# A change to a kernel

A Trainium2 kernel in Tile. Each change is traced through the code before it is run; then its result is given, and at the end why.

## The inputs

The reference program's inputs, by name, type and shape:

~~~text
x: float32 [6250, 128]
src: int32 [100000]
dst: int32 [100000]
edge_type_32: int32 [100000]
node_type_16: int32 [6250]
L0_gnn_Wk: float32 [2, 16, 128, 128]
L0_gnn_Wq: float32 [2, 16, 128, 128]
L0_gnn_Wv: float32 [2, 16, 128, 128]
L0_gnn_Wa: float32 [2, 16, 128, 128]
L0_gnn_Watt: float32 [2, 8, 32, 16, 16]
L0_gnn_Wmsg: float32 [2, 8, 32, 16, 16]
L0_gnn_pri: float32 [2, 8, 32]
L0_gnn_skip: float32 [2, 16]
L0_gnn_ln_g: float32 [2, 128]
L0_gnn_ln_b: float32 [2, 128]
L0_gnn_ff_w: float32 [128, 128]
L0_gnn_ff_b: float32 [128]
~~~

## The kernel

This version passes the check below. Parts that the changes do not touch are left out, as marked.

~~~python
from contextlib import ExitStack
import concourse.bass as bass
import concourse.tile as tile
from concourse import mybir
from concourse.bass import ds
from concourse.masks import make_identity
from concourse._compat import with_exitstack
F32 = mybir.dt.float32
BF16 = mybir.dt.bfloat16
I32 = mybir.dt.int32
U32 = mybir.dt.uint32
AF = mybir.ActivationFunctionType
ALU = mybir.AluOpType
AX = mybir.AxisListType
PSUM = bass.MemoryType.PSUM
DRAM = bass.MemoryType.DRAM
P = 128
J = 17
BIG = 1.0e30
LN_EPS = 1e-5
# ... lines 21 to 27 stand in the diff
OWN_SLOTS = (25, 21, 19, 18, 17, 16, 15, 15, 14, 12, 11)
MIXED_SLOTS = (42, 20, 16, 14, 9)
OWN, REST = 26, 2
AHEAD = 4
def windows_of_types(n, pad, types, width):
    import math
    gone = P * (1.0 - (1.0 - 1.0 / types) ** (n // P))
    low, high = [0], [0]
    for t in range(1, types):
        share = t / types
        mean = pad + n * share - gone * min(t, AHEAD)
        dev = math.sqrt(n * share * (1 - share))
        low.append(max(0, int((mean - 5.0 * dev) // P) * P))
        high.append(int(mean + 5.0 * dev) + 1)
    assert n / types + pad + 5.0 * math.sqrt(n / types) <= width
    left = n + pad - AHEAD * (gone - 5.0 * math.sqrt(P / 4.0) / 2.0)
    return low, high, -(-int(left) // P)
@with_exitstack
def kernel_body(
    ctx: ExitStack,
    tc: tile.TileContext,
    x: bass.AP,
    src: bass.AP,
    dst: bass.AP,
    etype: bass.AP,
    ntype: bass.AP,
    Wk: bass.AP,
    Wq: bass.AP,
    Wv: bass.AP,
    Wa: bass.AP,
    Watt: bass.AP,
    Wmsg: bass.AP,
    pri: bass.AP,
    skip: bass.AP,
    ln_g: bass.AP,
    ln_b: bass.AP,
    ff_w: bass.AP,
    ff_b: bass.AP,
    out: bass.AP,
):
    nc = tc.nc
    N, D = out.shape
    NP = x.shape[0]
    NT = NP // P
    EC = src.shape[1]
    NCH = EC // J
    L, TY, _, _ = Wk.shape
    _, H, RT, HS, _ = Watt.shape
    HP = H // 2
    TG = RT // 16
    TC = TY // NC
    LOW = bins_of_degrees(P * EC / N)
    CB, MB = len(OWN_SLOTS), len(MIXED_SLOTS)
    KB = list(OWN_SLOTS) * NC + list(MIXED_SLOTS)
    NB = len(KB)
    MIXED0 = NC * CB * P
    NR = NB * P
    TOP = NC * CB
    GB = [OWN + REST if b == TOP else KB[b] for b in range(NB)]
    KO = [sum(GB[:b]) for b in range(NB)]
    KS = sum(GB)
    NO = [sum(KB[:b]) for b in range(NB)]
    RK = (KB[TOP] - OWN) // REST
    assert KB[TOP] == OWN + RK * REST and RK * REST * H <= P and REST == 2
    PAD = P * EC + P
    STB0 = 4
    NEAR = 64
    assert D == P and H * HS == D and H == 8 and HS == 16 and EC % J == 0 and NP > N and L == 2
    assert max(KB) * H + P <= 512 and max(KB) <= P and min(KB) >= CH and NR >= NP and NB <= P and TY == NC * TC
    WIN = SB * P
    LO, HI, NS = windows_of_types(N, NP - N, TY, WIN)
    assert NS <= NT
    WC = max(HI[t] - LO[t] for t in range(TY)) + WIN
    WB = -(-WC // P)
    assert AHEAD <= SB and AHEAD <= TY and WC >= SB * P
    keep = ctx.enter_context(tc.tile_pool(name="keep", bufs=1))
    wts = ctx.enter_context(tc.tile_pool(name="wts", bufs=1))
    dram = ctx.enter_context(tc.tile_pool(name="dram", bufs=1, space=DRAM))
    tabs = [dram.tile([NP * RT, 2 * D], F32, name=f"tab{l}") for l in range(L)]
    kvs = dram.tile([PAD, 1], I32, name="kvs")
# ... lines 108 to 145 left out
    assert 2 * RT <= P and H * HS * HS == 2 * RT * 2 * HS
# ... lines 147 to 185 left out
    def superblocks_of_slots(many):
        def cuts(n, k):
# ... lines 188 to 191 left out
            for first in range(1, min(SB, n) + 1):
                for rest in cuts(n - first, k - 1):
                    yield (first, *rest)
        def sums(cut):
            at = [sum(cut[:j]) for j in range(len(cut))]
            return [(i0, k) for i0, k in zip(at, cut)]
        return min((sums(cut) for cut in cuts(len(many), -(-len(many) // SB))),
                   key=lambda of: max(sum(many[i0:i0 + k]) for i0, k in of))
# ... lines 200 to 206 left out
    class Held:
        def __init__(self, engine):
            self.engine = engine
        def __getattr__(self, name):
            issue = getattr(self.engine, name)
            def held(*args, **kwargs):
# ... lines 213 to 216 left out
            return held
# ... lines 218 to 222 left out
    on = On()
# ... lines 224 to 234 left out
    def linear_steps(pool, types, ntb, hT, n, outs):
        types = list(types)
        some = 2 if len(types) > TC else TC
        for t0 in range(0, len(types), some):
            xms = list(masked(pool, types[t0:t0 + some], ntb, hT, n))
# ... lines 240 to 246 left out
    def linear_of(pool, nps, types, ntb, hT, n, w):
        types = list(types)
        some, ps = 2 if len(types) > TC else TC, None
        for t0 in range(0, len(types), some):
            xms = list(masked(pool, types[t0:t0 + some], ntb, hT, n))
# ... lines 252 to 265 left out
    def table_block(pool, ps_pool, kT, vT, i, share, bufs, store, w=1, take=None, third=None):
# ... lines 267 to 269 left out
            st = take() if take else pool.tile([P, 16, 2 * D], F32, name="st", bufs=bufs)
# ... lines 271 to 329 left out
    tp = prep.enter_context(tc.tile_pool(name="tp", bufs=2))
# ... lines 331 to 353 left out
    above = pp.tile([P, P], F32, name="above")
    nc.vector.tensor_scalar(above, colf, rowf, None, op0=ALU.is_gt)
# ... lines 356 to 398 left out
    c_pss = [tnb.tile([P, SB * P], F32, name="tb") for _ in range(2)]
    b_pss = [tnb.tile([P, SB * P], F32, name="tb") for _ in range(2)]
# ... lines 401 to 404 left out
    by_e = turned([tnb.tile([P, SB * P], F32, name="tb") for _ in range(2)])
    pair_i = pp.tile([P, 1], I32, name="pair_i")
    takes = []
    def take():
        takes.append(takes.pop(0))
        return takes[-1]
    tables0 = []
    def put0(st, rows_of_piece):
# ... lines 413 to 419 left out
        tables0.append(put)
    def ahead_linears(hT, kT, vT, e0, e1):
        sl = slice(e0 * P, e1 * P)
        tr = tnb.tile([P, SB * P], F32, name="tb")
# ... lines 424 to 428 left out
            ps = tnb.tile([P, SB * P], F32, name="tb")
# ... lines 430 to 452 left out
    for i in range(2):
        takes.append(tp.tile([P, 16, 2 * D], F32, name="st", bufs=STB0))
    takes.append(wqa.rearrange("p a t d -> p (a t d)").rearrange("p (t c) -> p t c", t=16))
# ... lines 456 to 482 left out
    assert nowhere * P >= NP
# ... lines 484 to 486 left out
    cuts = [NT * c // 3 for c in range(4)]
    assert cuts[1] <= cuts[3] - cuts[2]
    for c0, i0 in enumerate(cuts[:3]):
        sl = slice(i0, cuts[c0 + 1])
        k = step = sl.stop - sl.start
        at1 = wide + (c0 % 2) * (cuts[3] - cuts[2]) * (P + 2 * NS)
        at2 = at1 + step * P
        row1 = sort_w[:, at1:at2].rearrange("p (i c) -> p i c", i=step)
        col1 = sort_w[:, at2:at2 + step * 2 * NS].rearrange("p (i a c) -> p i a c", i=step, a=2)
# ... lines 496 to 519 left out
    def fetch(t):
# ... lines 521 to 527 left out
        fetched.append(xg)
# ... lines 529 to 562 left out
    for l in range(L):
# ... lines 564 to 566 left out
        sks.append(sk)
# ... lines 568 to 584 left out
    def ordered(got, deg):
# ... lines 586 to 591 left out
        nc.tensor.matmul(pre_ps, above, deg, start=True, stop=True)
# ... lines 593 to 597 left out
        got.append((deg, ptr))
        yield
    sorted_first = []
    def degrees_any(got):
# ... lines 602 to 610 left out
        for c in range(NCH):
# ... lines 612 to 620 left out
            for j in range(J):
                sorted_first.append(
# ... lines 623 to 626 left out
    def degrees(got):
# ... lines 628 to 638 left out
        at = sums[:, 3 * NEAR:5 * NEAR].rearrange("p (a c) -> p a c", a=2)
# ... lines 640 to 657 left out
        def counts(c0):
# ... lines 659 to 672 left out
            counted.append((c0, ol, ov))
# ... lines 674 to 714 left out
            same = pp.tile([P, P], F32, name="same")
# ... lines 716 to 751 left out
    with tc.manual_schedule(engines={mybir.EngineType.Pool, *engines}):
        def rank_order():
# ... lines 754 to 789 left out
            many, upto, placed, limits = (sums[:, i] for i in range(4))
            def classes(of):
                return of.rearrange("p (c j) -> p c j", c=NC)
            nc.vector.tensor_copy(many, row_ps)
            for c in range(NC):
                nc.vector.tensor_tensor_scan(classes(upto)[:, c], classes(many)[:, c], caps, 0.0,
# ... lines 796 to 814 left out
            nc.vector.tensor_tensor(past.rearrange("p j c -> p c j"), classes(many),
# ... lines 816 to 888 left out
            for n, (i0, k) in enumerate(superblocks(NT)):
# ... lines 890 to 905 left out
                told.append((i0, k, ol, ov))
# ... lines 907 to 922 left out
            some = pp.tile([P, NB], I32, name="some")
# ... lines 924 to 934 left out
            for i0, k in superblocks(NB):
# ... lines 936 to 955 left out
                stored.append((rows(xrd, i0, k), xr[:, :k]))
# ... lines 957 to 964 left out
        def limits_of(meta, full, rest_at):
# ... lines 966 to 968 left out
            many = pp.tile([P, 1], I32, name="many_rows")
            nc.vector.tensor_scalar(many, past[:, 0:1], float(REST - 1), None, op0=ALU.add)
            nc.vector.tensor_single_scalar(many, many, REST.bit_length() - 1,
                                           op=ALU.arith_shift_right)
            nc.vector.tensor_copy(past[:, 1:2], many)
# ... lines 974 to 1001 left out
            rest_at.append(at)
# ... lines 1003 to 1042 left out
        held = {}
        def first0(got):
            n = spans(0)[1]
            assert HI[0] == 0 and HI[1] <= WIN == n * P
# ... lines 1047 to 1049 left out
            held.update(enumerate((hT, kT, vT)))
            got.append((kT, vT))
            for i0, k in ((0, 1), (1, n - 1)):
                sl = slice(i0 * P, (i0 + k) * P)
                tr = tnb.tile([P, SB * P], F32, name="tb")
# ... lines 1055 to 1062 left out
                    ps = tnb.tile([P, SB * P], F32, name="tb")
# ... lines 1064 to 1070 left out
        def linears0(got, t):
# ... lines 1072 to 1075 left out
            at = nc.values_load(shift_t[0:1, t:t + 1], engines=engines, min_val=0,
                                max_val=HI[t] - LO[t],
                                skip_runtime_bounds_check_because="held between 0 and the most")
# ... lines 1079 to 1086 left out
            for to, of, end in ((hT, held[0], old * P), (kT, held[1], HI[t]),
                                (vT, held[2], HI[t])):
# ... lines 1089 to 1092 left out
                tr = tnb.tile([P, SB * P], F32, name="tb")
# ... lines 1094 to 1101 left out
                ps = tnb.tile([P, SB * P], F32, name="tb")
# ... lines 1103 to 1109 left out
            held.clear()
            held.update(enumerate((hT, kT, vT)))
            got.append((kT, vT))
# ... lines 1113 to 1141 left out
    def arm(fast):
# ... lines 1143 to 1146 left out
        outs_put, results = [], []
        STB = 3 if fast else 2
        ep = ctx2.enter_context(tc.tile_pool(name="ep", bufs=2))
        npl = ctx2.enter_context(tc.tile_pool(name="npl", bufs=1))
# ... lines 1151 to 1153 left out
        turn, held = [0], None
        if fast:
            hold_ps = ctx2.enter_context(tc.tile_pool(name="hold", bufs=1, space=PSUM))
            held = hold_ps.tile([P, 2, SB * P], F32, name="held")
            assert max(OWN, *KB[:TOP], *KB[TOP + 1:]) * H <= 2 * D
        tps = ctx2.enter_context(tc.tile_pool(name="tps", bufs=2 if fast else 3, space=PSUM))
        sbs = []
        if fast:
# ... lines 1162 to 1172 left out
            assert len(mixed) < NC
# ... lines 1174 to 1183 left out
            by = npl.tile([NB, SB, P], BF16, name="by")
# ... lines 1185 to 1196 left out
            hr = npl.tile([P, SB, D], F32, name="hr", bufs=3 if fast else 1)
# ... lines 1198 to 1206 left out
        def queries0(got, i0, k, types):
# ... lines 1208 to 1217 left out
            q = ep.tile([P, SB, D], F32, name="q")
            yield from q_rows(ps, k, q[:, :k])
            got.append((q, ntb, (hr, None)))
        def queries1(got, i0, k, types):
            hq = ep.tile([P, SB, 3, D], F32, name="hq", tag="st", bufs=STB)
            nc.sync.dma_start(hq[:, :k].rearrange("p i a d -> p i (a d)"), rows(hqx, i0, k))
            ntb = yield from types_made(i0, k)
            got.append((hq[:, :, 1], ntb, (hq[:, :, 0], hq[:, :, 2])))
            yield
        def edges(l):
            queries = queries1 if l else queries0
            got, work, pieces, idle = [], [], [], [0.0]
            for _ in queries(got, *sbs[0]):
                pass
            def spread(work, gen, steps, slots):
                work.append([gen, steps / slots, 0.0])
            def tick(n):
                if late and not pieces:
                    idle[0] += 4 / PIECE * n
                    while idle[0] >= 1.0:
                        idle[0] -= 1.0
                        later()
                for of in (work, pieces):
                    if of:
                        w = of[0]
                        w[2] += w[1] * n
                        while w[2] >= 1.0:
                            w[2] -= 1.0
                            if next(w[0], of) is of:
                                of.pop(0)
                                break
            def rush(of, gen):
                while any(w[0] is gen for w in of):
                    for _ in of.pop(0)[0]:
                        pass
            def leave():
                for r in results:
                    r[0] -= 1
                if results and results[0][0] <= 0:
                    put_out(*results.pop(0)[1])
            def slots(s):
                return sum(GB[b] for b in range(sbs[s][0], sbs[s][0] + sbs[s][1]))
            def query(s, i):
                at = (2 + turn[0] % 2) * D
                turn[0] += 1
                nc.scalar.copy(held[:, 1, at:at + D], got[s][0][:, i, :])
                return held[:, 1, at:at + D]
            def moved(by, what, to):
                n = what.shape[1]
                ps = tps.tile([P, 2, SB * P], F32, name="tb")[:, 0, :n]
                nc.tensor.matmul(ps, by, what, start=True, stop=True)
                nc.scalar.copy(to, ps)
            def finished(s, i, chunks, kvt, a, sums, den):
                i0, k, _ = sbs[s]
                K = KB[i0 + i]
                av = a[:, :K, :]
                rest = None
                if i0 + i == TOP:
                    rest, chunks = kvt[-1], chunks[:-1]
                    moved(node_of, rest[:, 3, :RK * REST * H],
                          a[:, OWN:K, :].rearrange("p k h -> p (k h)"))
                    yield
                on.vector.tensor_tensor(
                    av, av, neg[:, NO[i0 + i]:NO[i0 + i] + K].unsqueeze(2)
                    .to_broadcast([P, K, H]), op=ALU.add)
                yield
                m = ep.tile([P, H], F32, name="m")
                on.vector.tensor_reduce(m, av.rearrange("p k h -> p h k"), axis=AX.X, op=ALU.max)
                yield
                on.vector.tensor_tensor(av, av, m.unsqueeze(1).to_broadcast([P, K, H]),
                                        op=ALU.subtract)
                yield
                w = av
                if rest is None:
                    w = held[:, 1, :K * H].rearrange("p (k h) -> p k h", h=H)
                on.scalar.activation(w, av, AF.Exp)
                if rest is not None:
                    moved(rows_of, a[:, OWN:K, :].rearrange("p k h -> p (k h)"),
                          rest[:, 3, :RK * REST * H])
                yield
# ... lines 1298 to 1304 stand in the diff
                        j0, j1 = chunks[j]
                        v = kvt[j][:, :j1 - j0, D:]
                        parts = [(v, v, j0)] if j else [
                            (acc, v[:, :wide], j0), (v[:, wide:], v[:, wide:], j0 + wide)]
                        for to, of, at in parts:
                            c = of.shape[1]
                            if c == 0:
                                continue
                            on.vector.tensor_tensor(
                                to.rearrange("p k (h d) -> p k h d", h=H),
                                of.rearrange("p k (h d) -> p k h d", h=H),
                                w[:, at:at + c, :].unsqueeze(3).to_broadcast([P, c, H, HS]),
                                op=ALU.mult)
                    if j:
                        j0, j1 = chunks[j - 1]
                        for c0 in range(0 if j > 1 else wide, j1 - j0, wide):
                            c = min(wide, j1 - j0 - c0)
                            on.vector.tensor_tensor(acc[:, :c], kvt[j - 1][:, c0:c0 + c, D:],
                                                    acc[:, :c], op=ALU.add)
                    yield
                if rest is not None:
                    wk = rest[:, 3, :RK * REST * H].rearrange("p (r c) -> p r c", r=RK)
                    on.vector.tensor_tensor(
                        wk, wk, nth.unsqueeze(2).to_broadcast([P, RK, REST * H]), op=ALU.mult)
                    wr = rest[:, 3, D:D + REST * H]
                    on.vector.tensor_reduce(wr, wk.rearrange("p r c -> p c r"), axis=AX.X,
                                            op=ALU.add)
                    yield
                    v = rest[:, :REST, D:].rearrange("p k (h d) -> p k h d", h=H)
                    on.vector.tensor_tensor(
                        v, v, wr.rearrange("p (k h) -> p k h", h=H).unsqueeze(3)
                        .to_broadcast([P, REST, H, HS]), op=ALU.mult)
                    on.vector.tensor_tensor(rest[:, 2, D:], rest[:, 0, D:], rest[:, 1, D:],
                                            op=ALU.add)
                    moved(node_of, rest[:, 2, D:], rest[:, 2, :D])
                    yield
                on.vector.tensor_reduce(sums[:, i, :], acc.rearrange("p k c -> p c k"),
                                        axis=AX.X, op=ALU.add)
                if rest is not None:
                    on.vector.tensor_tensor(sums[:, i, :], sums[:, i, :], rest[:, 2, :D],
                                            op=ALU.add)
                if i == k - 1:
                    spread(work, nodes(l, *sbs[s], sums, den, *got[s][1:], lambda gen: table(s, gen)),
                           (42 if l else 33) + (0 if len(sbs[s][2]) == TC else 13 if l else 41),
                           room(s))
            def asking(s):
                if l == 0 and mixed(s + 1):
                    return 26
                return 0.5 * GB[sbs[s][0]]
            def room(s):
                then = min(s + 1, len(sbs) - 1)
                if l or mixed(s):
                    return slots(then) - 0.5 * GB[sbs[then][0]]
                if s + 2 >= len(sbs):
                    return 0.75 * (slots(then) - 0.5 * GB[sbs[then][0]])
                return slots(then) - max(18, asking(then)) + 8
            def mixed(s):
                return l == 0 and s < len(sbs) and len(sbs[s][2]) > TC
            tables = {}
            def pace(s):
                return max(PIECE, 0.9 * slots(s + 2) / (TG * sbs[s][1]))
            def table(s, gen):
                if gen is None:
                    if s - 2 in tables:
                        rush(pieces, tables[s - 2])
                else:
                    tables[s] = gen
                    spread(pieces, gen, 4, PIECE - 1 if s + 4 >= len(sbs) else pace(s))
            before = iter(())
            q = query(0, 0)
            for s, (i0, k, types) in enumerate(sbs):
                asked = None
                if s + 1 < len(sbs):
                    asked = queries(got, *sbs[s + 1])
                    spread(work, asked, 24 if mixed(s + 1) else 11 if l == 0 else 8, asking(s))
                sums = ep.tile([P, SB, D], F32, name="sums")
                den = ep.tile([P, SB, H], F32, name="den")
                for i in range(k):
                    b = i0 + i
# ... lines 1384 to 1390 stand in the diff
                    then = []
                    def step(end=False):
                        if next(before, then) is then and not then:
                            if i + 1 < k:
                                then.append(query(s, i + 1))
                            elif asked and (end or work == [] or all(w[0] is not asked
                                                                     for w in work)):
                                rush(work, asked)
# ... lines 1399 to 1405 stand in the diff
                            get = nc.gpsimd.indirect_dma_start(
                                out=kv[:, j - j0, :], out_offset=None, in_=tabs[l][:],
                                in_offset=bass.IndirectOffsetOnAxis(ap=ell[:, at:at + 1], axis=0))
                            if l == 1:
                                for put in puts:
                                    tc.add_manual_dep(
                                        get.ins, put.ins.name,
                                        mybir.DependencyInfo(mybir.DependencyClass.Sync,
                                                             mybir.DependencyReason.DATA),
                                        reason="rows of the table")
                                puts.clear()
                        kk = kv[:, :c, :D]
                        rest = b == TOP and j0 == OWN
                        if rest:
                            moved(rows_of, got[s][0][:, i, :], kv[:, 2, :D])
                        of = kv[:, 2, :D] if rest else q
# ... lines 1422 to 1427 stand in the diff
                        nc.vector.tensor_reduce(to, kk.rearrange("p k (h d) -> p k h d", h=H),
                                                axis=AX.X, op=ALU.add)
                        if rest:
                            nc.vector.tensor_tensor(
                                kv[:, 3, :RK * c * H].rearrange("p (r c) -> p r c", r=RK),
# ... lines 1433 to 1438 stand in the diff
                        tick(c / 3)
                        leave()
                    for _ in before:
                        pass
                    if not then:
                        step(end=True)
                    before = finished(s, i, chunks, kvt, a, sums, den)
                    q = then[0] if then else None
            for _ in before:
                pass
            while results:
                put_out(*results.pop(0)[1])
            while work or pieces or late:
                if late and not pieces:
                    later()
                for of in (work, pieces, pieces, pieces):
                    if of and next(of[0][0], of) is of:
                        of.pop(0)
            while results:
                put_out(*results.pop(0)[1])
        def normalized(acc, den, i0, k):
            rd = ep.tile([P, SB, H], F32, name="rd")
            on.vector.reciprocal(rd[:, :k], den[:, :k])
            yield
            on.vector.tensor_tensor(
                rd[:, :k], rd[:, :k],
                nonempty[:, i0:i0 + k].unsqueeze(2).to_broadcast([P, k, H]), op=ALU.mult)
            yield
            hag = ep.tile([P, SB, D], F32, name="hag", bufs=1)
            on.vector.tensor_tensor(
                hag[:, :k].rearrange("p i (h d) -> p (i h) d", h=H),
                acc[:, :k].rearrange("p i (h d) -> p (i h) d", h=H),
                rd[:, :k].rearrange("p i h -> p (i h)").unsqueeze(2).to_broadcast([P, k * H, HS]),
                op=ALU.mult)
            return hag
        def rstd_of(mv, k):
            rs = npl.tile([P, SB], F32, name="rs")
            on.scalar.activation(rs[:, :k], mv[:, :k, 1], AF.Ln, bias=eps)
            v = npl.tile([P, SB], F32, name="v")
            on.vector.tensor_scalar(v[:, :k], mv[:, :k, 1], LN_EPS, -0.5, op0=ALU.add, op1=ALU.mult)
            yield
            on.scalar.activation(rs[:, :k], rs[:, :k], AF.Exp, scale=-0.5)
            yield
            t = npl.tile([P, SB], F32, name="t")
            on.vector.tensor_tensor(t[:, :k], rs[:, :k], rs[:, :k], op=ALU.mult)
            yield
            on.vector.tensor_tensor(t[:, :k], t[:, :k], v[:, :k], op=ALU.mult)
            yield
            on.vector.scalar_tensor_tensor(rs[:, :k], t[:, :k], 1.5, rs[:, :k],
                                           op0=ALU.add, op1=ALU.mult)
            yield
            return rs
        def stats(mv, what, k):
            bn = npl.tile([P, SB, 6], F32, name="bn")
            for i in range(k):
                on.vector.bn_stats(bn[:, i], what(i))
            yield
            for i in range(k):
                on.vector.bn_aggr(mv[:, i, :], bn[:, i])
            yield
        def nodes(l, i0, k, types, sums, den, ntb, hr, table):
            n = k * P
            hr, xr = hr
            last = l == L - 1
            final = fast and i0 == sbs[-1][0]
            hag = yield from normalized(sums, den, i0, k)
            yield
            hT = transposed(nps, lambda i: hag[:, i, :], k)
            yield
            y = yield from linear_of(npl, nps, types, ntb, hT, n, wa)
            yield
            th = npl.tile([P, SB * P], F32, name="th")
            on.scalar.activation(th[:, :n], y[:, :n], AF.Tanh, scale=0.5)
            hb = npl.tile([P, SB, D], F32, name="hb")
            for i in range(k):
                on.scalar.activation(hb[:, i, :], hr[:, i, :], AF.Copy,
                                     scale=beta[:, l, i0 + i:i0 + i + 1])
            yield
            on.vector.scalar_tensor_tensor(th[:, :n], th[:, :n], 1.0, y[:, :n],
                                           op0=ALU.add, op1=ALU.mult)
# ... lines 1519 to 1536 left out
                on.vector.scalar_tensor_tensor(hs[:, i, :], hs[:, i, :], rs[:, i:i + 1], bt[:, l],
                                               op0=ALU.mult, op1=ALU.add)
            yield
            hT = transposed(nps, lambda i: hs[:, i, :], k)
            if last and xr is None:
                xr = old_rows(xrd, i0, k)
            yield
            if not last:
                if fast and i0 == sbs[0][0]:
                    ps = tps.tile([P, 2, SB * P], F32, name="tb")
                    spread_edge_weights(turned([ps[:, i] for i in range(2)]))
                if fast and len(types) > TC:
                    h2 = npl.tile([P, SB * P], F32, name="h2", tag="hb")
                    on.scalar.copy(h2[:, :n], hT[:, :n])
                    yield
                    table(None)
                    outs = []
                    for js in ((0, 1), (2,)):
                        outs += [nps.tile([P, SB * P], F32, name="nb") for _ in js]
                        for t0 in range(0, TY, 2):
                            xms = list(masked(npl, types[t0:t0 + 2], ntb, h2, n))
                            yield
                            for t, xm in xms:
                                for j in js:
                                    on.tensor.matmul(outs[j][:, :n], wkqv[:, j, t, :], xm[:, :n],
                                                     start=(t == 0), stop=(t == TY - 1))
                            yield
                        for j in js[:2 - js[0]]:
                            to = npl.tile([P, SB * P], F32, name=f"kvT{j}", bufs=2)
                            on.scalar.copy(to[:, :n], outs[j][:, :n])
                            outs[j] = to
                elif fast:
                    xms = list(masked(npl, types, ntb, hT, n))
                    yield
                    table(None)
                    outs = []
                    for j in range(3):
                        ps = nps.tile([P, SB * P], F32, name="nb")
                        outs.append(ps)
                        for t, xm in xms:
                            on.tensor.matmul(ps[:, :n], wkqv[:, j, t, :], xm[:, :n],
                                             start=(t == types[0]), stop=(t == types[-1]))
                            if t % 2:
                                yield
                        if j < 2:
                            to = npl.tile([P, SB * P], F32, name=f"kvT{j}", bufs=2)
                            on.scalar.copy(to[:, :n], ps[:, :n])
                            outs[j] = to
                        if j == 1 and final:
                            table(pieces_of(i0, k, outs[0], outs[1], True))
                else:
                    outs = [nps.tile([P, SB * P], F32, name="nb") for _ in range(3)]
                    typed_linear(npl, types, ntb, hT, n, [(outs[j], wkqv[:, j]) for j in range(3)])
                    for j in range(2):
                        to = npl.tile([P, SB * P], F32, name=f"kvT{j}", bufs=2)
                        on.scalar.copy(to[:, :n], outs[j][:, :n])
                        outs[j] = to
                yield from q_rows(outs[2], k, hq[:, :k, 1])
                yield
                nc.sync.dma_start(rows(hqd, i0, k), hq[:, :k].rearrange("p i a d -> p i (a d)"))
                if not final:
                    table(pieces_of(i0, k, outs[0], outs[1]))
                return
            h2 = npl.tile([P, SB * P], F32, name="h2", tag="th")
            on.scalar.copy(h2[:, :n], hT[:, :n])
            yield
            f = nps.tile([P, SB * P], F32, name="nb")
            on.tensor.matmul(f[:, :n].rearrange("p (i d) -> p i d", i=k), one_row,
                             ffb.unsqueeze(1).to_broadcast([1, k, D]), start=True, stop=False)
            on.tensor.matmul(f[:, :n].rearrange("p (i d) -> p i d", i=k), ident, xr[:, :k],
                             start=False, stop=False)
            for i in range(k):
                s = slice(i * P, (i + 1) * P)
                on.tensor.matmul(f[:, s], h2[:, s], ffw, start=False, stop=(i == k - 1))
            yield
            yield from stats(mv, lambda i: f[:, i * P:(i + 1) * P], k)
            rs = yield from rstd_of(mv, k)
            o = npl.tile([P, SB * P], F32, name="o", tag="kvT0", bufs=2).rearrange(
                "p (i d) -> p i d", i=SB)
            for i in range(k):
# ... lines 1617 to 1623 stand in the diff
        def later():
            for what in late:
                what[0] -= 1
            while late and late[0][0] <= 0:
                scatter(*late.pop(0)[1])
        def scatter(tg, st, b):
            put = nc.gpsimd.indirect_dma_start(
                out=tabs[1].rearrange("(n t) c -> n (t c)", t=16),
                out_offset=bass.IndirectOffsetOnAxis(ap=row2[:, tg, b:b + 1], axis=0),
                in_=st.rearrange("p t c -> p (t c)"), in_offset=None,
                bounds_check=NP * TG - 1, oob_is_err=False)
            if fast:
                for other in puts:
                    tc.declare_no_dep(put.ins, other.ins, reason="rows of other nodes")
                puts.append(put)
        def pieces_of(i0, k, kT, vT, final=False):
            def steps(gen):
                for _ in gen:
                    for _ in range(2):
                        later()
                        yield
            for i in range(k):
                def store(tg, st, b=i0 + i):
                    late.append([8, (tg, st, b)])
                yield from steps(table_block(ep, tps, kT, vT, i, (2,) if final else (), STB,
                                             store, 2 if fast else 1,
                                             third=held if final else None))
            while late and not fast:
                later()
        def put_out(o, i0, i):
            b = i0 + i
            put = nc.gpsimd.indirect_dma_start(
                out=out, out_offset=bass.IndirectOffsetOnAxis(ap=node[:, b:b + 1], axis=0),
                in_=o[:, i, :], in_offset=None, bounds_check=N - 1, oob_is_err=False)
            if fast:
                for other in outs_put:
                    tc.declare_no_dep(put.ins, other.ins, reason="rows of other nodes")
                outs_put.append(put)
        def edges_any(l):
            with tc.tile_pool(name="sp", bufs=1) as sp:
                if l == 0:
                    for i0, k, types in sbs:
                        got = []
                        for _ in queries0(got, i0, k, types):
                            pass
                        nc.sync.dma_start(rows(qrd, i0, k), got[0][0][:, :k])
                qa = sp.tile([P, NB, D], F32, name="qa")
                nc.sync.dma_start(qa, (hqd[:, D:] if l else qrd).rearrange("(b p) d -> p b d", p=P))
                acc = sp.tile([P, NB, D], F32, name="sacc")
                den = sp.tile([P, NB, H], F32, name="sden")
                m = sp.tile([P, NB, H], F32, name="sm")
                left = sp.tile([P, NB], F32, name="left")
                pos = sp.tile([P, NB], I32, name="pos")
                nc.vector.memset(acc, 0.0)
                nc.vector.memset(den, 0.0)
                nc.vector.memset(m, -BIG)
                nc.vector.tensor_copy(left, degr)
                nc.vector.tensor_copy(pos, start)
                rounds = nc.values_load(deepest[0:1, 0:1], min_val=1, max_val=P * EC)
                with tc.For_i(0, rounds, 1):
                    for b in range(NB):
                        ki = sp.tile([P, 1], I32, name="ki", bufs=2)
                        nc.gpsimd.indirect_dma_start(
                            out=ki, out_offset=None, in_=kvs[:],
                            in_offset=bass.IndirectOffsetOnAxis(ap=pos[:, b:b + 1], axis=0))
                        kv = sp.tile([P, 2 * D], F32, name="skv", bufs=2)
                        nc.gpsimd.indirect_dma_start(
                            out=kv, out_offset=None, in_=tabs[l][:],
                            in_offset=bass.IndirectOffsetOnAxis(ap=ki[:, 0:1], axis=0))
                        off = sp.tile([P, 1], F32, name="off", bufs=2)
                        nc.vector.tensor_scalar(off, left[:, b:b + 1], 0.0, -BIG,
                                                op0=ALU.is_le, op1=ALU.mult)
                        nc.vector.tensor_tensor(kv[:, :D], kv[:, :D], qa[:, b, :], op=ALU.mult)
                        e = sp.tile([P, 2, H], F32, name="se", bufs=2)
                        a = sp.tile([P, H], F32, name="sa", bufs=2)
                        nc.vector.tensor_reduce(a, kv[:, :D].rearrange("p (h d) -> p h d", h=H),
                                                axis=AX.X, op=ALU.add)
                        nc.vector.tensor_scalar(a, a, off, None, op0=ALU.add)
                        mn = sp.tile([P, H], F32, name="smn", bufs=2)
                        nc.vector.tensor_tensor(mn, m[:, b, :], a, op=ALU.max)
# ... lines 1704 to 1709 left out
                        for what, w in ((acc[:, b, :], e[:, 0]), (kv[:, D:], e[:, 1])):
# ... lines 1711 to 1713 left out
                        nc.vector.tensor_tensor(acc[:, b, :], acc[:, b, :], kv[:, D:], op=ALU.add)
# ... lines 1715 to 1718 left out
                for i0, k, types in sbs:
                    made = []
                    for _ in nodes(l, i0, k, types, acc[:, i0:i0 + k], den[:, i0:i0 + k],
                                   types_of(i0, k),
                                   (old_rows(hqd[:, :D] if l else xrd, i0, k), None),
                                   made.append):
# ... lines 1725 to 1728 left out
        if not fast:
            for i0, k in superblocks(NT):
# ... lines 1731 to 1742 left out
                for i in range(k):
# ... lines 1744 to 1748 left out
                    for _ in table_block(ep, tps, outs[0], outs[1], i, (), STB, store):
# ... lines 1750 to 1757 left out
                        [tps.tile([P, 1, SB * P], F32, name="tb")[:, 0] for _ in range(2)]))
# ... lines 1759 to 1779 left out
def kernel(**inputs):
# ... lines 1781 to 1798 left out
    for name, a in given.items():
        arrays[f"in_{name}_dram"] = a
        args.append(nc.dram_tensor(f"in_{name}_dram", a.shape, mybir.dt.from_np(a.dtype),
                                   kind="ExternalInput").ap())
    args.append(nc.dram_tensor("out_0_dram", (n, d), F32, kind="ExternalOutput").ap())
# ... lines 1804 to 1806 left out
    return r.results[0]["out_0_dram"]
~~~

## The check

Each version is built for the chip and then run in the instruction-level simulator with its race detector on. The run must end, and the outputs must be finite and agree with the reference within bounds. A version can fail by a data race, a semaphore race, a deadlock, NaN or inf, wrong values, a read of memory that it has not written, or a refusal by the build. The simulator fills memory that was never written with NaN and refuses most reads of bytes that still belong to an earlier tile. Tile gives a tile its slot at its first write; tiles of one tag take their slots in the order in which the code first writes them, while other ready work may be reordered; a deadlock over slots is found when the kernel is built. The race detector takes semaphore waits and drains, with what follows from them, as order. Queue order serves between TensorE's matmuls and transposes, except in the row-tile case below; on another engine it does not order a compute instruction's write after an earlier compute instruction's read, whatever the distance. It also counts as data races, when nothing orders them, two engines on one PSUM bank and 32-partition quadrant, reads included; two matmuls from different row tiles of one tiling mode into one bank and quadrant; and two Pool instructions in which different Q7 cores both read or both write the same 16 partitions, the cores being counted from each operand's start partition. A wait on an engine's compute instruction covers its earlier compute instructions. Most reads of SBUF or PSUM bytes last written under another tensor's name are refused, padding included.

## Change 1, to the kernel above

~~~diff
--- before.py
+++ after.py
@@ -21,7 +21,8 @@
 SB = 4
 NC = 4
 BINS = P // NC
-CH = 4
+CH = 7
+SUMS = 4
 PIECE = 6
 def bins_of_degrees(lam):
     return max(0, int(lam - 3.0 * lam ** 0.5))
@@ -1298,7 +1299,7 @@
                 yield
                 on.vector.tensor_reduce(den[:, i, :], w.rearrange("p k h -> p h k"),
                                         axis=AX.X, op=ALU.add)
-                acc = held[:, 0].rearrange("p (k c) -> p k c", k=CH)
+                acc = held[:, 0].rearrange("p (k c) -> p k c", k=SUMS)
                 wide = acc.shape[1]
                 for j in range(len(chunks) + 1):
                     if j < len(chunks):
@@ -1384,7 +1385,10 @@
                     K = KB[b]
                     a = ep.tile([P, max(KB), H], F32, name="a")
                     own = OWN if b == TOP else K
-                    chunks = [(j, min(j + CH, own)) for j in range(0, own, CH)]
+                    many = -(-own // CH)
+                    cuts = [own * c // many for c in range(many + 1)]
+                    chunks = list(zip(cuts, cuts[1:]))
+                    assert chunks[0][1] >= SUMS
                     if b == TOP:
                         chunks.append((OWN, OWN + REST))
                     kvt = []
@@ -1399,7 +1403,7 @@
                                 then.append(query(s + 1, 0))
                     for j0, j1 in chunks:
                         c = j1 - j0
-                        kv = ep.tile([P, CH, 2 * D], F32, name="kv", bufs=12)
+                        kv = ep.tile([P, CH, 2 * D], F32, name="kv", bufs=7)
                         kvt.append(kv)
                         for j in range(j0, j1):
                             at = KO[b] + j
@@ -1422,6 +1426,7 @@
                         stream[nc.vector] = nc.vector.tensor_tensor(
                             kk, kk, of.unsqueeze(1).to_broadcast([P, c, D]), op=ALU.mult)
                         step()
+                        step()
                         tick(c / 3)
                         to = (kv[:, 3, D:D + c * H].rearrange("p (k h) -> p k h", h=H) if rest
                               else a[:, j0:j1, :])
@@ -1433,6 +1438,7 @@
                                 nth.unsqueeze(2).to_broadcast([P, RK, c * H]),
                                 kv[:, 3, D:D + c * H].unsqueeze(1).to_broadcast([P, RK, c * H]),
                                 op=ALU.mult)
+                        step()
                         step()
                         tick(c / 3)
                         step()
@@ -1617,7 +1623,7 @@
                 on.vector.tensor_scalar(o[:, i, :], f[:, i * P:(i + 1) * P], mv[:, i, 0:1],
                                         rs[:, i:i + 1], op0=ALU.subtract, op1=ALU.mult)
                 if fast and not final:
-                    results.append([7 + 2 * i, (o, i0, i)])
+                    results.append([4 + i, (o, i0, i)])
                 else:
                     put_out(o, i0, i)
         late = []
~~~

### Trace

1. Hunks in order.
 - Constants: `CH` goes from 4 to 7 and a new `SUMS = 4` appears.
 - `finished`: the accumulator view of PSUM tile `held[:, 0]` is split by `SUMS` instead of `CH`.
 - `edges`: chunks become near-equal cuts, with an assert on the first.
 - Tag `kv` in pool `ep`: shape [P, 7, 256], 7 slots instead of 12.
 - Two hunks add one `step()` each, so a chunk has five steps instead of three.
 - `nodes`: a result's countdown goes from `7 + 2 * i` to `4 + i`.

2. Accumulator. `held` is [P, 2, 512] F32, so `held[:, 0]` is 2 KiB, one bank. With k=4, `acc` is [P, 4, 128] and `wide` is 4. A split by 7 would not divide 512, and `SUMS` avoids it. The printed assert reading `min(KB) >= CH` becomes 9 >= 7, which holds.

3. Chunk sizes, from `cuts = [own * c // many ...]`.
 - 25: many 4, cuts 0, 6, 12, 18, 25.
 - 21: 7, 7, 7. 19: 6, 6, 7. 16: 5, 5, 6. 15: 5, 5, 5. 14: 7, 7. 11: 5, 6.
 - TOP, own 26: cuts 0, 6, 13, 19, 26, plus the appended (26, 28).
 - 20: 6, 7, 7. 9: 4, 5.
 No size passes 7, so `kv[:, j - j0, :]` stays inside the tile. The smallest first chunk is 4, which satisfies `assert chunks[0][1] >= SUMS`. The names `cuts` and `many` become locals of `edges`; no printed line of `edges` reads the outer ones.

4. Does the sum still take each slot once when a chunk is wider than the accumulator? Take own 25.
 - j=0: `acc` gets `v[:, :4]` times w at 0..3; `v[:, 4:]`, two slots, is multiplied in place at 4..5.
 - j=1: chunk 1 (6 slots) is multiplied in place; then c0 in `range(wide, 6, 4)` gives c0=4, c=2, so `acc[:, :2]` gets the two left over.
 - j=2: `range(0, 6, 4)` gives pieces of 4 and 2 of chunk 1.
 - j=4: chunk 3, 7 slots, as 4 and 3.
 All four rows of `acc` are written at j=0, so the final reduce reads no stale row. For a first chunk of 4, `of` has no rows and `if c == 0: continue` skips it; at j=1 `range(4, 4, 4)` is empty. The arithmetic closes.

5. The rest tile. It uses `kv[:, 2]` and `kv[:, 3]`. RK is (42-26)/2 = 8, so `RK * REST * H` is 128 columns, within D. Row 3's upper half holds c*H = 16 columns. Rows 0 and 1 come from the gathers, row 2 from `moved` and, in its upper half, from the add of rows 0 and 1, row 3 from the reduce, the multiply and `moved`: every read has a writer under the same tile name. Rows 4 to 6 are never read for it.

6. Seven `kv` slots: can a gather wait for a reader coded behind work that needs that gather? Readers of a block's chunks stay in `before`, advanced by `step()` during the next block. Counting yields in `finished` (two stand between the Exp and the `den` reduce), a plain block does j=0 in step 6, and chunk c is last read in step 7+c (a first chunk of 4 already in step 6). For TOP the extra yield at the start makes it 8+c.
 - Before chunk m of the next block, 5m steps have been coded.
 - Previous block with 4 chunks: m=0 has 5 live, m=1 has 6, m=2 (10 steps, chunks 0 to 3 released) has 3.
 - Previous block TOP with 5 tiles: m=0 has 6, m=1 has exactly 7, m=2 (10 steps, chunks 0 to 2 released) has 5.
 - TOP as the current block, after at most 4 tiles: m=2 finds 3 live, m=3 four, m=4 five.
 At the block's end `for _ in before: pass` drains the rest. The tight point is 7 of 7 at m=1 after TOP, and the next gather, m=2, finds its slot's readers already coded. With three steps per chunk, only 6 would precede m=2 and TOP's chunk 0 would still be held; the two added `step()` lines are what close this.

7. Earlier `query`. With more steps the generator ends sooner, so `query(s, i + 1)` is coded mid-block. It writes `held[:, 1]` at column 256 or 384 by `turn[0] % 2`, while the current q is the other half; the half overwritten belongs to the previous block, whose products are all coded earlier. `w` takes at most 25*8 = 200 columns, below 256. ScalarE writes a bank VectorE reads, which the Trainium skill's PSUM page calls a collision if simultaneous; Tile puts any same-bank pair of engines in one tensor in order. For the next superblock, the call needs `got[s + 1]`: either `asked` has left `work`, having appended, or `end` makes `rush` finish it. No index error.

8. Nodes work starts at a different moment. `sums` and `den` have rotating `ep` slots. `spread(work, nodes(...))` occurs at the generator's end, now after about 9 to 14 steps, two to three chunks, against three to five smaller chunks before. That is no later in slots (about 11 to 15 against 13 to 20). The `work` list is first in, first out, so `asked` for a later superblock still follows the nodes before it; `hq` slots in tag `st` keep their order.

9. Countdown of results. `leave()` lowers every entry once per chunk and pops at most one. Delays 4, 5, 6, 7 pop on successive chunks. Tile `o` shares `kvT0` with 2 slots, so its slot is needed two superblocks later. The smallest plausible superblock, 15, 14, 12, 11, has 3+2+2+2 = 9 chunks, so about 18 leaves intervene against 7 needed. `put_out` is coded after `o` is written, so its read is ordered by Tile; an earlier put only shortens Pool's slack.

10. Ticks. `tick(c / 3)` three times gives c per chunk, so the total rate per slot is unchanged; the inner `while` loops take larger bursts. `later()` inside pieces is driven by the pieces themselves, so `st` release order keeps its form. The layer 1 `add_manual_dep` still attaches to the first gather found with a non-empty `puts`.

11. Space: 7 × 7168 = 50176 bytes against 12 × 4096 = 49152, a growth of 1024 bytes a partition. The total cannot be formed from the printed lines. Any use of `CH` in omitted lines is likewise unseen.

12. Weighing. No fault follows from the printed lines. The riskiest new access is the gather into the reused `kv` slot in the block after TOP, closed by the added `step()` calls that code TOP's chunk 0 reader first. What remains is the unseen 1 KiB margin. The version is expected to pass.

Verdict before the run: it passes the check (chance of passing: 83 in 100).

### Result

The version passed the check. It also gave the right result on a Trainium2 chip.

## Why change 1 passed

A near version deadlocked:

~~~text
DeadlockException: Deadlock detected!
Tile kv_7318 (needed by I-7321, InstDMACopy from kernel.py::1410) is waiting for a slot of tag 'kv' (without tag= or offset=, a tile's tag is its name) of pool 'ep' (bufs=6); all of that tag's slots are held by kv_6974, kv_7014, kv_7074, kv_7123, kv_7190, kv_7249.
Tile hr_8180 (needed by I-8181, InstDMACopy from kernel.py::1199) is waiting for a slot of tag 'hr' (without tag= or offset=, a tile's tag is its name) of pool 'npl' (bufs=3); all of that tag's slots are held by hr_6578, hr_7010, hr_7655.
[cut]
~~~

From that version to this one:

~~~diff
--- before.py
+++ after.py
@@ -22,5 +22,5 @@
 NC = 4
 BINS = P // NC
-CH = 8
+CH = 7
 SUMS = 4
 PIECE = 6
@@ -1404,5 +1404,5 @@
                     for j0, j1 in chunks:
                         c = j1 - j0
-                        kv = ep.tile([P, CH, 2 * D], F32, name="kv", bufs=6)
+                        kv = ep.tile([P, CH, 2 * D], F32, name="kv", bufs=7)
                         kvt.append(kv)
                         for j in range(j0, j1):
@@ -1427,4 +1427,5 @@
                             kk, kk, of.unsqueeze(1).to_broadcast([P, c, D]), op=ALU.mult)
                         step()
+                        step()
                         tick(c / 3)
                         to = (kv[:, 3, D:D + c * H].rearrange("p (k h) -> p k h", h=H) if rest
@@ -1438,4 +1439,5 @@
                                 kv[:, 3, D:D + c * H].unsqueeze(1).to_broadcast([P, RK, c * H]),
                                 op=ALU.mult)
+                        step()
                         step()
                         tick(c / 3)
~~~

The easiest place to break is the reuse of `kv` slots. A block's chunks stay held until `finished` has read them, and while the next block's gathers are coded, `finished` advances only by the `step()` calls among them. Tiles of one tag take slots in code order, so a gather can never start when its slot's last reader is coded behind work that needs that same gather and must stay behind that work.

In a plain block, chunk c is last read in step 7+c (a first chunk of 4 already in step 6); for TOP it is 8+c, and its rest tile is read until step 14. Five steps per chunk give 10 steps before the third gather. After TOP's five tiles, live tiles count 6, 7, then 5, within `bufs=7`. With three steps per chunk the third gather would need an eighth slot (not run).

The near version had three steps per chunk and `bufs=6`. A four-chunk block plus two gathers fills six slots. The third gather follows only 6 steps, while chunk 0 is released by step 7. The message's six holders and waiting `kv_7318` fit this count. The pair is likely 25 then 21, though the message does not name the blocks; after TOP the second gather would already fail. The `hr` wait likely follows from the same stall.

The earlier kernel had 12 slots, and its peak by the same count is 11. The slot rule comes from the message and the stated check, the counts from the code.

The trace in hindsight. The forecast was right. Step 6 decided it: it counted 7 of 7 slots after TOP and tied the third gather to the two added `step()` lines. It did not separate the plain case, where seven slots would suffice even at three steps per chunk (not run). Steps 8 and 9 rest on how blocks fall into superblocks, which left-out lines decide ("smallest plausible superblock" is a guess). That guess likely misses the five `MIXED_SLOTS`: cut into two superblocks of at most four, they leave one with 7 chunks or fewer, not 9. Step 11's open doubts, the 1024 bytes of growth and unseen uses of `CH`, are settled for this build by the pass, and the chip run gave the right result.

To carry over. When chunks grow and a pool tag gets fewer slots, count, before each gather, the tiles whose last reader is coded later, including the block with an extra tile and extra yields. Check the slot count and the number of generator steps per chunk together.
